# A change to a kernel

A Trainium2 kernel in Tile. Each change is traced through the code before it is run; then its result is given, and at the end why.

## The inputs

From the reference program:

~~~python
kernel_name = 'mk_macaron_d2_jaxref_r4_8c5c6d'
~~~

The reference program's inputs, by name, type and shape:

~~~text
L0_attn_x: float32 [8, 512, 256]
L0_attn_wq: float32 [256, 256]
L0_attn_wk: float32 [256, 256]
L0_attn_wv: float32 [256, 256]
L0_attn_in_proj_w: float32 [768, 256]
L0_attn_in_proj_b: float32 [768]
L0_attn_out_w: float32 [256, 256]
L0_attn_out_b: float32 [256]
L0_ffn_Wg: float32 [256, 8]
L0_ffn_W1: float32 [8, 256, 1024]
L0_ffn_b1: float32 [8, 1024]
L0_ffn_W2: float32 [8, 1024, 256]
L0_ffn_b2: float32 [8, 256]
L1_attn_w_q: float32 [16, 256, 64]
L1_attn_w_k: float32 [16, 256, 64]
L1_attn_w_v: float32 [16, 256, 64]
L1_attn_w_o: float32 [1024, 256]
L1_ffn_gate_w: float32 [16, 256]
L1_ffn_w1: float32 [16, 256, 128]
L1_ffn_w2: float32 [16, 128, 256]
L1_ffn_w3: float32 [16, 256, 128]
L1_ffn_ws1: float32 [256, 256]
L1_ffn_ws2: float32 [256, 256]
L1_ffn_ws3: float32 [256, 256]
~~~

## The kernel

This version passes the check below. Parts that the changes do not touch are left out, as marked.

~~~python
from contextlib import ExitStack
import numpy as np
import concourse.bass as bass
import concourse.tile as tile
from concourse import mybir
from concourse.masks import make_identity
F32 = mybir.dt.float32
BF16 = mybir.dt.bfloat16
I32 = mybir.dt.int32
AF = mybir.ActivationFunctionType
ALU = mybir.AluOpType
AX = mybir.AxisListType
PSUM = bass.MemoryType.PSUM
DRAM = bass.MemoryType.DRAM
P = 128
B, S, D = 8, 512, 256
NT = B * S
TT = NT // P
DC = D // P
QT = S // P
EPS = 1e-5
E0, FF = 8, 1024
K0 = NT * 2 // E0
ST = K0 // P
FC = FF // P
H0, HD0 = 16, 16
NEG = -1.0e30
H1, DK1 = 16, 64
E1, INTER, SHARED = 16, 128, 256
N_GROUPS, TOPK_GROUPS, TOPK = 4, 2, 4
CH = 512
def bc(ap, axis, n):
    shape = list(ap.shape)
    shape.insert(axis, n)
    return ap.unsqueeze(axis).to_broadcast(shape)
class Kernel:
    def __init__(self, ctx, tc, w):
        self.tc, self.nc, self.w = tc, tc.nc, w
        nc = self.nc
        self.const = const = ctx.enter_context(tc.tile_pool(name="const", bufs=1))
        resid = ctx.enter_context(tc.tile_pool(name="resid", bufs=1))
        self.dram = ctx.enter_context(tc.tile_pool(name="dram", bufs=1, space=DRAM))
        self.x = resid.tile([P, TT, D], F32, name="x")
# ... lines 44 to 46 left out
        self.ident = const.tile([P, P], F32, name="ident")
        make_identity(nc, self.ident)
        self.ones = const.tile([P, P], F32, name="ones")
        nc.gpsimd.memset(self.ones, 1.0)
        self.tri = const.tile([P, P], F32, name="tri")
# ... lines 52 to 55 left out
        self.ident_h = const.tile([P, P], BF16, name="ident_h")
        nc.vector.tensor_copy(self.ident_h, self.ident)
        causal = const.tile([P, P], F32, name="causal")
# ... lines 59 to 63 left out
        self.causal_h = const.tile([P, P], BF16, name="causal_h")
        nc.vector.tensor_copy(self.causal_h, causal)
        iota_i = const.tile([P, P], I32, name="iota_i")
        nc.gpsimd.iota(iota_i, pattern=[[1, P]], base=0, channel_multiplier=0)
        self.iota = const.tile([P, P], F32, name="iota")
        nc.vector.tensor_copy(self.iota, iota_i)
        tok_i = const.tile([P, TT], I32, name="tok_i")
        nc.gpsimd.iota(tok_i, pattern=[[P, TT]], base=0, channel_multiplier=1)
        self.tokid = const.tile([P, TT], F32, name="tokid")
        nc.vector.tensor_copy(self.tokid, tok_i)
        self.desc = const.tile([P, E1], F32, name="desc")
        nc.vector.tensor_scalar(self.desc, self.iota[:, 0:E1], -1.0, float(E1), ALU.mult, ALU.add)
        self.carry = const.tile([P, E0, TT], F32, name="carry")
        nc.vector.memset(self.carry, 1.0)
        nc.vector.memset(self.carry[:, :, 0:1], 0.0)
    def ln_stats(self, pool):
        nc = self.nc
        mv = pool.tile([P, TT, 2], F32, name="mv")
        rstd = pool.tile([P, TT], F32, name="rstd")
        G = 8
        for g in range(TT // G):
            ts = slice(g * G, g * G + G)
            st = pool.tile([P, G, 6], F32, name="bn", bufs=2)
            for i in range(G):
                nc.vector.bn_stats(st[:, i, :], self.x[:, g * G + i, :])
                nc.vector.bn_aggr(mv[:, g * G + i, :], st[:, i, :])
            ve = pool.tile([P, G], F32, name="ve", bufs=2)
            nc.vector.tensor_scalar(ve, mv[:, ts, 1], EPS, None, ALU.add)
            sd = pool.tile([P, G], F32, name="sd", bufs=2)
            nc.scalar.activation(sd, ve, AF.Sqrt)
            y = pool.tile([P, G], F32, name="y0", bufs=2)
            nc.vector.reciprocal(y, sd)
            u = pool.tile([P, G], F32, name="u0", bufs=2)
            nc.vector.tensor_tensor(u, y, y, ALU.mult)
            nc.vector.tensor_tensor(u, u, ve, ALU.mult)
            nc.vector.tensor_scalar(u, u, -0.5, 1.5, ALU.mult, ALU.add)
            nc.vector.tensor_tensor(rstd[:, ts], u, y, ALU.mult)
        return mv, rstd
    def ln_apply(self, stats, g, xn, xnT, psum, tag, bufs):
        nc = self.nc
        mv, rstd = stats
        for i in range(QT):
            t = g * QT + i
            nc.vector.tensor_scalar(
                xn[:, i, :], self.x[:, t, :], mv[:, t, 0:1], rstd[:, t : t + 1],
                ALU.subtract, ALU.mult,
            )
        for c in range(DC):
            tp = psum.tile([P, CH], F32, name="tp", tag=tag, bufs=bufs)
            for i in range(QT):
                nc.tensor.transpose(tp[:, i * P : i * P + P], xn[:, i, c * P : c * P + P], self.ident)
            self.evict(xnT[:, c, :], tp, c)
    def evict(self, out, in_, n):
        if n % 2:
            self.nc.scalar.copy(out, in_)
        else:
            self.nc.vector.tensor_copy(out, in_)
    def ffn0(self, n):
        with ExitStack() as ctx:
            self._ffn0(ctx, n)
    def _ffn0(self, ctx, n):
        nc, tc, w = self.nc, self.tc, self.w
        pool = ctx.enter_context(tc.tile_pool(name=f"f0_{n}", bufs=1))
        wpool = ctx.enter_context(tc.tile_pool(name=f"f0w_{n}", bufs=2))
        psum = ctx.enter_context(tc.tile_pool(name=f"f0p_{n}", bufs=2, space=PSUM))
        xn_d = self.dram.tile([NT, D], F32, name=f"xn_d{n}")
        acc_d = self.dram.tile([NT, D], F32, name=f"acc_d{n}")
        xn_rows = xn_d.rearrange("(t p) d -> p t d", p=P)
        acc_rows = acc_d.rearrange("(t p) d -> p t d", p=P)
        wg = pool.tile([P, DC, E0], F32, name="wg")
        nc.sync.dma_start(out=wg, in_=w["Wg"].rearrange("(c p) e -> p c e", p=P))
        b1 = pool.tile([P, E0, FC], F32, name="b1")
        nc.sync.dma_start(out=b1, in_=w["b1"].rearrange("p (e c) -> p e c", e=E0))
        b2 = pool.tile([1, E0, D], F32, name="b2")
# ... lines 138 to 141 left out
        s = pool.tile([P, E0, TT], F32, name="s")
        with tc.tile_pool(name=f"f0ln_{n}", bufs=3) as lnp:
            stats = self.ln_stats(pool)
            lg = psum.tile([P, TT, E0], F32, name="lg", tag="rt", bufs=1)
            for g in range(TT // QT):
                xn = lnp.tile([P, QT, D], F32, name="xn")
                xnT = lnp.tile([P, DC, CH], F32, name="xnT")
# ... lines 149 to 160 left out
        rt = ctx.enter_context(tc.tile_pool(name=f"f0r_{n}", bufs=1))
        shape = [P, E0, TT]
        def count(mask):
            r = rt.tile([P, E0], F32, name="r", bufs=2)
            nc.vector.tensor_reduce(r, mask, AX.X, ALU.add)
            cnt = psum.tile([P, E0], F32, name="cnt", tag="rt", bufs=1)
            nc.tensor.matmul(cnt, lhsT=self.ones, rhs=r, start=True, stop=True)
            return cnt
        thr = rt.tile([P, E0], F32, name="thr")
        nc.vector.memset(thr, 0.0)
        for bit in range(29, -1, -1):
            cand = rt.tile([P, E0], F32, name="cand", bufs=2)
# ... lines 173 to 175 left out
            ge = rt.tile(shape, F32, name="ge", bufs=2)
            nc.vector.tensor_tensor(ge, s, bc(cand, 2, TT), ALU.is_ge)
            cnt = count(ge)
            took = rt.tile([P, E0], F32, name="took", bufs=2)
            nc.vector.scalar_tensor_tensor(took, cnt, float(K0), cand, ALU.is_ge, ALU.mult)
            nc.vector.tensor_tensor(thr, thr, took, ALU.max)
        def prefix(out, mask):
            pp = psum.tile([P, 2, E0 * TT], F32, name="pp", tag="rt", bufs=1)
            flat = mask.rearrange("p e t -> p (e t)")
            nc.tensor.matmul(pp[:, 0, :], lhsT=self.tri, rhs=flat, start=True, stop=True)
            nc.tensor.matmul(pp[:, 1, :], lhsT=self.ones, rhs=flat, start=True, stop=True)
            inc = rt.tile([P, E0 * TT], F32, name="inc", bufs=2)
            nc.vector.tensor_tensor_scan(
                inc, self.carry.rearrange("p e t -> p (e t)"), pp[:, 1, :], 0.0, ALU.mult, ALU.add
            )
            nc.vector.tensor_tensor(inc, inc, pp[:, 1, :], ALU.subtract)
            nc.vector.tensor_tensor(out.rearrange("p e t -> p (e t)"), inc, pp[:, 0, :], ALU.add)
        sel = rt.tile(shape, F32, name="sel")
        nc.vector.tensor_tensor(sel, s, bc(thr, 2, TT), ALU.is_gt)
        eq = rt.tile(shape, F32, name="eq")
        nc.vector.tensor_tensor(eq, s, bc(thr, 2, TT), ALU.is_equal)
        need = rt.tile([P, E0], F32, name="need")
        nc.vector.tensor_scalar(need, count(sel), -1.0, float(K0), ALU.mult, ALU.add)
        pos = rt.tile(shape, F32, name="pos")
# ... lines 200 to 206 left out
        pos_i = rt.tile(shape, I32, name="pos_i")
        nc.vector.tensor_copy(pos_i, pos)
        part_i = rt.tile(shape, I32, name="part_i")
        nc.vector.tensor_scalar(part_i, pos_i, 7, None, ALU.arith_shift_right)
        hi = rt.tile(shape, F32, name="hi")
        nc.vector.tensor_copy(hi, part_i)
        part_j = rt.tile(shape, I32, name="part_j")
        nc.vector.tensor_scalar(part_j, pos_i, P - 1, None, ALU.bitwise_and)
        lo = rt.tile(shape, F32, name="lo")
        nc.vector.tensor_copy(lo, part_j)
        rows = rt.tile([P, E0, TT, 2 * ST], F32, name="rows")
        two = rows[:, :, :, ST : 2 * ST].rearrange("p e t c -> p (e t) c")
        hot = rt.tile([P, E0 * TT, ST], F32, name="hot")
# ... lines 220 to 228 left out
        idx = pool.tile([P, E0, ST], I32, name="idx")
        gate = pool.tile([P, E0, ST], F32, name="gate")
        act = ctx.enter_context(tc.tile_pool(name=f"f0a_{n}", bufs=2))
        def indices(e):
            ps = psum.tile([P, 2 * ST], F32, name="psI", tag="psI", bufs=1)
            for tb in range(TT // 8):
                hot_lo = act.tile([P, 8, P], F32, name="hot_lo")
# ... lines 236 to 238 left out
                for i in range(8):
                    t = tb * 8 + i
                    nc.tensor.matmul(
                        ps, lhsT=hot_lo[:, i, :], rhs=rows[:, e, t, :],
                        start=(t == 0), stop=(t == TT - 1),
                    )
            nc.vector.tensor_copy(idx[:, e, :], ps[:, 0:ST])
            nc.vector.tensor_scalar(gate[:, e, :], ps[:, ST : 2 * ST], 0.5, None, ALU.mult)
        def gather(e):
            exT = act.tile([P, DC, K0], F32, name="exT")
            for h in range(ST // QT):
                ex = act.tile([P, QT, D], F32, name="ex", bufs=3)
                for i in range(QT):
                    st = h * QT + i
                    nc.gpsimd.indirect_dma_start(
                        out=ex[:, i, :], out_offset=None, in_=xn_d[:, :],
                        in_offset=bass.IndirectOffsetOnAxis(ap=idx[:, e, st : st + 1], axis=0),
                        bounds_check=NT - 1, oob_is_err=True,
                    )
                for c in range(DC):
                    tp = psum.tile([P, CH], F32, name="tp", tag="tp")
                    for i in range(QT):
                        nc.tensor.transpose(tp[:, i * P : i * P + P], ex[:, i, c * P : c * P + P], self.ident)
                    nc.vector.tensor_copy(exT[:, c, h * CH : h * CH + CH], tp)
            return exT
        def weights(e):
            w1 = wpool.tile([P, DC, FF], F32, name="w1")
            nc.sync.dma_start(out=w1, in_=w["W1"][e].rearrange("(c p) f -> p c f", p=P))
            w2 = wpool.tile([P, FC, D], F32, name="w2")
            nc.sync.dma_start(out=w2, in_=w["W2"][e].rearrange("(c p) h -> p c h", p=P))
            return w1, w2
        def expert(e, exT, w1, w2):
            for h in range(K0 // CH):
                hid = act.tile([P, FC, CH], F32, name="hid")
                for f in range(FC):
                    hp = psum.tile([P, CH], F32, name="hp", tag="h")
                    for c in range(DC):
                        nc.tensor.matmul(
                            hp, lhsT=w1[:, c, f * P : f * P + P], rhs=exT[:, c, h * CH : h * CH + CH],
                            start=(c == 0), stop=(c == DC - 1),
                        )
                    nc.scalar.activation(hid[:, f, :], hp, AF.Gelu, bias=b1[:, e, f : f + 1])
                for i in range(QT):
                    st = h * QT + i
                    op = psum.tile([P, D], F32, name="op", tag="o")
                    nc.tensor.matmul(op, lhsT=self.ones[0:1, :], rhs=b2[:, e, :], start=True, stop=False)
                    for f in range(FC):
                        nc.tensor.matmul(
                            op, lhsT=hid[:, f, i * P : i * P + P], rhs=w2[:, f, :],
                            start=False, stop=(f == FC - 1),
                        )
                    ob = act.tile([P, D], F32, name="ob", bufs=4)
                    nc.vector.tensor_scalar(ob, op, gate[:, e, st : st + 1], None, ALU.mult)
                    nc.gpsimd.indirect_dma_start(
                        out=acc_d[:, :],
                        out_offset=bass.IndirectOffsetOnAxis(ap=idx[:, e, st : st + 1], axis=0),
                        in_=ob, in_offset=None,
                        bounds_check=NT - 1, oob_is_err=True, compute_op=ALU.add,
                    )
        wts = weights(0)
# ... lines 299 to 308 left out
        for g in range(4):
            ts = slice(g * 8, g * 8 + 8)
            nc.sync.dma_start(out=self.x[:, ts, :], in_=acc_rows[:, ts, :])
    def attend(self, units, epool, psum):
        nc = self.nc
        def products(n, nk, ex, values, done):
            for j in range(2):
                tp = psum.tile([P, CH], F32, name="tp", tag="m", bufs=3)
                for k in range(nk):
                    nc.tensor.transpose(tp[:, k * P : k * P + P], ex[:, j, k * P : k * P + P], self.ident)
                exT = epool.tile([P, CH], F32, name="eT", bufs=4)
                self.evict(exT[:, : nk * P], tp[:, : nk * P], n + j)
                for k in range(nk):
                    out, v = values(j, k)
                    nc.tensor.matmul(
                        out, lhsT=exT[:, k * P : k * P + P], rhs=v, start=(k == 0), stop=(k == nk - 1)
                    )
            done()
        pending = None
        for n, (scores, nk, sums, values, done) in enumerate(units):
            sp = psum.tile([P, 2, CH], F32, name="sp", tag="s", bufs=2)
            scores(sp)
            nmax = epool.tile([P, 2], F32, name="nmax", bufs=4)
            nc.vector.tensor_reduce(nmax, sp[:, :, : nk * P], AX.X, ALU.max, negate=True)
            ex = epool.tile([P, 2, CH], F32, name="ex", bufs=3)
            for j in range(2):
                nc.scalar.activation(
                    ex[:, j, : nk * P], sp[:, j, : nk * P], AF.Exp,
                    bias=nmax[:, j : j + 1], accum_out=sums[:, j : j + 1],
                )
            if pending is not None:
                products(*pending)
            pending = (n, nk, ex, values, done)
        products(*pending)
    def attn0(self):
        with ExitStack() as ctx:
            self._attn0(ctx)
    def _attn0(self, ctx):
        nc, tc, w = self.nc, self.tc, self.w
        pool = ctx.enter_context(tc.tile_pool(name="a0", bufs=1))
        work = ctx.enter_context(tc.tile_pool(name="a0w", bufs=2))
        epool = ctx.enter_context(tc.tile_pool(name="a0e", bufs=2))
        psum = ctx.enter_context(tc.tile_pool(name="a0p", bufs=1, space=PSUM))
        def load(name, cols):
            t = pool.tile([P, DC, cols], F32, name=f"{name}_sb")
            nc.sync.dma_start(out=t, in_=w[name].rearrange("(c p) o -> p c o", p=P))
            return t
        first = [load(x, D) for x in ("wqT", "wkT", "wvT")]
        cos = pool.tile([P, S], F32, name="cos_sb")
        nc.sync.dma_start(out=cos, in_=w["cosT"])
        sin = pool.tile([P, S], F32, name="sin_sb")
        nc.sync.dma_start(out=sin, in_=w["sinT"])
        NC = H0 // 4
        second = [load(x, NC * P) for x in ("wqiT", "wkiT")]
        bqk = pool.tile([P, 2, NC], F32, name="bqk_sb")
        nc.sync.dma_start(out=bqk, in_=w["bqk"].rearrange("p (a c) -> p a c", a=2))
        nc.vector.tensor_scalar(bqk[:, 0, :], bqk[:, 0, :], 1.0 / HD0**0.5, None, ALU.mult)
        wvi = load("wviT", D)
        bv = pool.tile([1, D], F32, name="bv_sb")
        nc.sync.dma_start(out=bv, in_=w["bv"])
        wo = load("owT", D)
        bo = pool.tile([1, D], F32, name="bo_sb")
        nc.sync.dma_start(out=bo, in_=w["bo"])
        stats = self.ln_stats(pool)
        def prepare(b):
            xn = work.tile([P, QT, D], F32, name="xn")
            xnT = work.tile([P, DC, CH], F32, name="xnT")
            self.ln_apply(stats, b, xn, xnT, psum, "m", 3)
            roped = []
            for n in range(3):
                halves = []
                for c in range(DC):
                    pp = psum.tile([P, CH], F32, name="pp", tag="m", bufs=3)
                    for k in range(DC):
                        nc.tensor.matmul(
                            pp, lhsT=first[n][:, k, c * P : c * P + P], rhs=xnT[:, k, :],
                            start=(k == 0), stop=(k == DC - 1),
                        )
                    xc = work.tile([P, CH], F32, name=f"xc{c}")
                    nc.vector.tensor_tensor(xc, pp, cos, ALU.mult)
                    xs = work.tile([P, CH], F32, name=f"xs{c}")
                    nc.vector.tensor_tensor(xs, pp, sin, ALU.mult)
                    halves.append((xc, xs))
                r = work.tile([P, DC, CH], F32, name=f"rope{n}")
                (ec, es), (oc, os_) = halves
                nc.gpsimd.tensor_tensor(r[:, 0, :], ec, os_, ALU.add)
                nc.gpsimd.tensor_tensor(r[:, 1, :], oc, es, ALU.subtract)
                roped.append(r)
            vh = work.tile([P, QT, D], F32, name="vh")
            for i in range(QT):
                pp = psum.tile([P, D], F32, name="pv", tag="m", bufs=3)
                nc.tensor.matmul(pp, lhsT=self.ones[0:1, :], rhs=bv, start=True, stop=False)
                for k in range(DC):
                    nc.tensor.matmul(
                        pp, lhsT=roped[2][:, k, i * P : i * P + P], rhs=wvi[:, k, :],
                        start=False, stop=(k == DC - 1),
                    )
                self.evict(vh[:, i, :], pp, i)
            return roped, vh
        def heads(roped, c):
            out = []
            for n in range(2):
                pp = psum.tile([P, CH], F32, name="pq", tag="m", bufs=3)
                for k in range(DC):
                    nc.tensor.matmul(
                        pp, lhsT=second[n][:, k, c * P : c * P + P], rhs=roped[n][:, k, :],
                        start=(k == 0), stop=(k == DC - 1),
                    )
                qk = work.tile([P, CH], F32, name=f"qk{n}", bufs=3)
                nc.scalar.activation(
                    qk, pp, AF.Identity, bias=bqk[:, n, c : c + 1], scale=(1.0 / HD0**0.5, 1.0)[n]
                )
                out.append(qk)
            return out
        def project(b, o):
            for i in range(QT):
                t = b * QT + i
                tp = psum.tile([P, DC, P], F32, name="tpo", tag="m", bufs=3)
                for c in range(DC):
                    nc.tensor.transpose(tp[:, c, :], o[:, i, c * P : c * P + P], self.ident)
                oT = work.tile([P, DC, P], F32, name="oT")
                nc.vector.tensor_copy(oT, tp)
                yp = psum.tile([P, D], F32, name="yp", tag="m", bufs=3)
                nc.tensor.matmul(yp, lhsT=self.ones[0:1, :], rhs=bo, start=True, stop=False)
                for c in range(DC):
                    nc.tensor.matmul(yp, lhsT=oT[:, c, :], rhs=wo[:, c, :], start=False, stop=(c == DC - 1))
                nc.vector.tensor_tensor(self.x[:, t, :], self.x[:, t, :], yp, ALU.add)
        def unit(b, c, qt, h, q, k, vh, op, sums, o):
            def scores(sp):
                cols = slice(qt * P, qt * P + P)
                for j in range(2):
                    r = slice(32 * (h + j), 32 * (h + j) + HD0)
                    nc.tensor.matmul(
                        sp[:, j, : (qt + 1) * P], lhsT=q[r, cols], rhs=k[r, : (qt + 1) * P],
                        start=True, stop=False,
                    )
                    nc.tensor.matmul(
                        sp[:, j, cols], lhsT=self.ident_h, rhs=self.causal_h, start=False, stop=True
                    )
            def values(j, kt):
                at = (4 * c + h + j) * HD0
                return op[:, qt, h + j, :], vh[:, kt, at : at + HD0]
            def done():
                if qt < QT - 1 or h == 0:
                    return
                rec = work.tile([P, QT, 4], F32, name="rec", bufs=3)
                nc.vector.reciprocal(rec, sums)
                nc.vector.tensor_tensor(
                    o[:, :, 4 * c * HD0 : 4 * (c + 1) * HD0].rearrange("p q (h d) -> p q h d", h=4),
                    op, bc(rec, 3, HD0), ALU.mult,
                )
                if c == NC - 1:
                    project(b, o)
            return scores, qt + 1, sums[:, qt, h : h + 2], values, done
        def units():
            nxt = prepare(0)
            for b in range(B):
                roped, vh = nxt
                o = work.tile([P, QT, D], F32, name="o")
                qk = heads(roped, 0)
                for c in range(NC):
                    q, k = qk
                    op = psum.tile([P, QT, 4, HD0], F32, name="op", tag="o", bufs=1)
                    sums = work.tile([P, QT, 4], F32, name="sums", bufs=3)
                    for qt in range(QT):
                        for h in (0, 2):
                            yield unit(b, c, qt, h, q, k, vh, op, sums, o)
                        if qt == 1 and c < NC - 1:
                            qk = heads(roped, c + 1)
                    if c == 1 and b < B - 1:
                        nxt = prepare(b + 1)
        self.attend(units(), epool, psum)
    def attn1(self):
        with ExitStack() as ctx:
            self._attn1(ctx)
    def _attn1(self, ctx):
        nc, tc, w = self.nc, self.tc, self.w
        pool = ctx.enter_context(tc.tile_pool(name="a1", bufs=1))
        work = ctx.enter_context(tc.tile_pool(name="a1w", bufs=2))
        epool = ctx.enter_context(tc.tile_pool(name="a1e", bufs=2))
        psum = ctx.enter_context(tc.tile_pool(name="a1p", bufs=1, space=PSUM))
        HK = H1 * DK1
        NC = HK // P
        def load(name):
            t = pool.tile([P, DC, HK], F32, name=f"{name}_sb")
            nc.sync.dma_start(out=t, in_=w[name].rearrange("(c p) o -> p c o", p=P))
            return t
        wv, wq, wk = load("w_v"), load("w_q"), load("w_k")
        wo = pool.tile([P, NC, D], F32, name="w_o_sb")
        nc.sync.dma_start(out=wo, in_=w["w_o"].rearrange("(c p) d -> p c d", p=P))
        stats = self.ln_stats(pool)
        def prepare(b):
            xn = work.tile([P, QT, D], F32, name="xn")
            xnT = work.tile([P, DC, CH], F32, name="xnT")
            self.ln_apply(stats, b, xn, xnT, psum, "m", 3)
            rows = self.x[:, b * QT : b * QT + QT, :]
            nc.gpsimd.tensor_tensor(rows, rows, xn, ALU.add)
            v = work.tile([P, QT, HK], F32, name="v")
            for i in range(QT):
                for h in range(HK // CH):
                    pp = psum.tile([P, CH], F32, name="pv", tag="m", bufs=3)
                    for k in range(DC):
                        nc.tensor.matmul(
                            pp, lhsT=xnT[:, k, i * P : i * P + P], rhs=wv[:, k, h * CH : h * CH + CH],
                            start=(k == 0), stop=(k == DC - 1),
                        )
                    self.evict(v[:, i, h * CH : h * CH + CH], pp, h)
            return xnT, v
        def heads(xnT, c):
            out = []
            for n, wt in enumerate((wq, wk)):
                pp = psum.tile([P, CH], F32, name="pq", tag="m", bufs=3)
                for k in range(DC):
                    nc.tensor.matmul(
                        pp, lhsT=wt[:, k, c * P : c * P + P], rhs=xnT[:, k, :],
                        start=(k == 0), stop=(k == DC - 1),
                    )
                qk = work.tile([P, CH], F32, name=f"qk{n}", bufs=3)
                if n == 0:
                    nc.scalar.mul(qk, pp, 1.0 / DK1**0.5)
                else:
                    nc.vector.tensor_copy(qk, pp)
                out.append(qk)
            return out
        def project(b, z):
            for i in range(QT):
                t = b * QT + i
                zT = work.tile([P, NC, P], F32, name="zT")
                for g in range(NC // 4):
                    tp = psum.tile([P, 4, P], F32, name="tpz", tag="m", bufs=3)
                    for c in range(4):
                        at = (g * 4 + c) * P
                        nc.tensor.transpose(tp[:, c, :], z[:, i, at : at + P], self.ident)
                    self.evict(zT[:, g * 4 : g * 4 + 4, :], tp, g)
                yp = psum.tile([P, D], F32, name="yp", tag="m", bufs=3)
                for c in range(NC):
                    nc.tensor.matmul(yp, lhsT=zT[:, c, :], rhs=wo[:, c, :], start=(c == 0), stop=(c == NC - 1))
                nc.vector.tensor_tensor(self.x[:, t, :], self.x[:, t, :], yp, ALU.add)
        def unit(b, c, qt, q, k, v, op, sums, z):
            def scores(sp):
                for j in range(2):
                    r = slice(DK1 * j, DK1 * j + DK1)
                    nc.tensor.matmul(
                        sp[:, j, :], lhsT=q[r, qt * P : qt * P + P], rhs=k[r, :], start=True, stop=True
                    )
            def values(j, kt):
                at = (2 * c + j) * DK1
                return op[:, qt, j, :], v[:, kt, at : at + DK1]
            def done():
                if qt < QT - 1:
                    return
                rec = work.tile([P, QT, 2], F32, name="rec", bufs=3)
                nc.vector.reciprocal(rec, sums)
                nc.vector.tensor_tensor(
                    z[:, :, c * P : c * P + P].rearrange("p q (h d) -> p q h d", h=2),
                    op, bc(rec, 3, DK1), ALU.mult,
                )
                if c == NC - 1:
                    project(b, z)
            return scores, QT, sums[:, qt, :], values, done
        def units():
            nxt = prepare(0)
            for b in range(B):
                xnT, v = nxt
                z = work.tile([P, QT, HK], F32, name="z", bufs=1)
                qk = heads(xnT, 0)
                for c in range(NC):
                    q, k = qk
                    op = psum.tile([P, QT, 2, DK1], F32, name="op", tag="o", bufs=1)
                    sums = work.tile([P, QT, 2], F32, name="sums", bufs=3)
                    for qt in range(QT):
                        yield unit(b, c, qt, q, k, v, op, sums, z)
                        if qt == 1 and c < NC - 1:
                            qk = heads(xnT, c + 1)
                    if c == NC // 2 and b < B - 1:
                        nxt = prepare(b + 1)
        self.attend(units(), epool, psum)
    def ffn1(self, n, out=None):
        with ExitStack() as ctx:
            self._ffn1(ctx, n, out)
    def topk(self, pool, vals, n, k):
        nc = self.nc
        shape = [P, TT, n]
        left = pool.tile(shape, F32, name=f"left{n}")
        nc.vector.tensor_copy(left, vals)
        sel = pool.tile(shape, F32, name=f"sel{n}")
        for r in range(k):
            m = pool.tile([P, TT], F32, name="m", bufs=2)
            nc.vector.tensor_reduce(m, left, AX.X, ALU.max)
            rank = pool.tile(shape, F32, name=f"rank{n}")
            nc.vector.tensor_tensor(rank, left, bc(m, 2, n), ALU.is_equal)
            nc.vector.tensor_tensor(rank, rank, bc(self.desc[:, 0:n], 1, TT), ALU.mult)
            m = pool.tile([P, TT], F32, name="m", bufs=2)
# ... lines 602 to 612 left out
    def _ffn1(self, ctx, n, out):
        nc, tc, w = self.nc, self.tc, self.w
        pool = ctx.enter_context(tc.tile_pool(name=f"f1_{n}", bufs=1))
        work = ctx.enter_context(tc.tile_pool(name=f"f1w_{n}", bufs=2))
        psum = ctx.enter_context(tc.tile_pool(name=f"f1p_{n}", bufs=1, space=PSUM))
        gw = pool.tile([P, DC, E1], F32, name="gw")
        nc.sync.dma_start(out=gw, in_=w["gate_wT"].rearrange("(c p) e -> p c e", p=P))
        w1 = pool.tile([P, E1, DC, INTER], F32, name="w1_sb")
        w3 = pool.tile([P, E1, DC, INTER], F32, name="w3_sb")
        w2 = pool.tile([P, E1, D], F32, name="w2_sb")
# ... lines 623 to 627 left out
        SC = SHARED // P
        ws1 = pool.tile([P, DC, SHARED], F32, name="ws1_sb")
        nc.sync.dma_start(out=ws1, in_=w["ws1"].rearrange("(c p) i -> p c i", p=P))
        ws3 = pool.tile([P, DC, SHARED], F32, name="ws3_sb")
        nc.sync.dma_start(out=ws3, in_=w["ws3"].rearrange("(c p) i -> p c i", p=P))
        ws2 = pool.tile([P, SC, D], F32, name="ws2_sb")
        nc.sync.dma_start(out=ws2, in_=w["ws2"].rearrange("(c p) d -> p c d", p=P))
        stats = self.ln_stats(pool)
        xnT = [pool.tile([P, DC, CH], F32, name=f"xnT{g}") for g in range(NT // CH)]
        lg = psum.tile([P, TT, E1], F32, name="lg", tag="lg")
        for g in range(NT // CH):
            xn = work.tile([P, QT, D], F32, name="xn")
# ... lines 640 to 646 left out
        coef = pool.tile([P, TT, E1], F32, name="coef")
        m = pool.tile([P, TT], F32, name="m", bufs=2)
# ... lines 649 to 651 left out
        m = pool.tile([P, TT], F32, name="m", bufs=2)
# ... lines 653 to 655 left out
        GS = E1 // N_GROUPS
        grouped = coef.rearrange("p t (g j) -> p (t g) j", g=N_GROUPS)
        best = pool.tile([P, TT, N_GROUPS], F32, name="best")
        nc.vector.tensor_reduce(best.rearrange("p t g -> p (t g)"), grouped, AX.X, ALU.max)
        gmask = self.topk(pool, best, N_GROUPS, TOPK_GROUPS)
        masked = pool.tile([P, TT, E1], F32, name="masked")
# ... lines 662 to 667 left out
        def hidden(g, wa, wb):
            hs = []
            for wt in (wa, wb):
                hp = psum.tile([P, CH], F32, name="hp", tag="h", bufs=4)
                for c in range(DC):
                    nc.tensor.matmul(hp, lhsT=wt[:, c, :], rhs=xnT[g][:, c, :], start=(c == 0), stop=(c == DC - 1))
                hs.append(hp)
            sg = work.tile([P, CH], F32, name="sg")
            nc.scalar.activation(sg, hs[0], AF.Silu)
            a = work.tile([P, CH], F32, name="a", bufs=4)
            nc.vector.tensor_tensor(a, sg, hs[1], ALU.mult)
            return a
        def outputs(g, a, rhs, e):
            for i in range(QT):
                t = g * QT + i
                yp = psum.tile([P, D], F32, name="yp", tag="y", bufs=3)
                for c, (at, wt) in enumerate(zip(a, rhs)):
                    nc.tensor.matmul(
                        yp, lhsT=at[:, i * P : i * P + P], rhs=wt, start=(c == 0), stop=(c == len(a) - 1)
                    )
                nc.vector.scalar_tensor_tensor(
                    self.x[:, t, :], yp, 0.5 if e is None else coef[:, t, e : e + 1], self.x[:, t, :],
                    ALU.mult, ALU.add,
                )
# ... lines 692 to 709 left out
        if out is not None:
            self.store(out_rows, pending[0])
    def store(self, rows, g):
        ts = slice(g * QT, g * QT + QT)
        self.nc.sync.dma_start(out=rows[:, ts, :], in_=self.x[:, ts, :])
def tile_kernel(tc, w, out):
    with ExitStack() as ctx:
        k = Kernel(ctx, tc, w)
        k.ffn0(0)
        k.attn0()
        k.ffn0(1)
        k.ffn1(0)
        k.attn1()
        k.ffn1(1, out)
def rope_tables():
    i = np.arange(D // 2, dtype=np.float32)
    theta = np.power(np.float32(10000.0), np.float32(-2.0) * (i - np.float32(1.0)) / np.float32(D))
    ang = np.arange(S, dtype=np.float32)[:, None] * theta.astype(np.float32)[None, :]
    return np.ascontiguousarray(np.cos(ang).T), np.ascontiguousarray(np.sin(ang).T)
def layouts(i):
    perm = np.concatenate([np.arange(0, D, 2), np.arange(1, D, 2)])
    in_w, in_b = i["L0_attn_in_proj_w"], i["L0_attn_in_proj_b"]
    def padded(rows):
        r = rows.reshape(H0, HD0, -1)
        out = np.zeros((H0, 32, r.shape[2]), rows.dtype)
        out[:, :HD0] = r
        return out.reshape(H0 * 32, -1)
    cos, sin = rope_tables()
    bq, bk, bv = in_b[:D], in_b[D : 2 * D], in_b[2 * D :]
    bqk = [padded(b[:, None]).reshape(H0 // 4, P).T for b in (bq, bk)]
# ... lines 740 to 770 left out
def program(arrays, body):
    import concourse.bacc as bacc
    nc = bacc.Bacc("TRN2", target_bir_lowering=False, num_devices=1)
    w = {
        name: nc.dram_tensor(f"in_{name}", a.shape, mybir.dt.from_np(a.dtype), kind="ExternalInput").ap()
        for name, a in arrays.items()
    }
    out = nc.dram_tensor("out_0", (NT, D), F32, kind="ExternalOutput").ap()
    with tile.TileContext(nc) as tc:
        body(tc, w, out)
    return nc
def kernel(**inputs):
    from concourse.bass_utils import run_bass_kernel_spmd
    arrays = {k: np.ascontiguousarray(v) for k, v in layouts({k: np.asarray(v) for k, v in inputs.items()}).items()}
    nc = program(arrays, tile_kernel)
    r = run_bass_kernel_spmd(nc, [{f"in_{k}": v for k, v in arrays.items()}], core_ids=[0])
    return r.results[0]["out_0"].reshape(B, S, D)
~~~

## The check

Each version is built for the chip and then run in the instruction-level simulator with its race detector on. The run must end, and the outputs must be finite and agree with the reference within bounds. A version can fail by a data race, a semaphore race, a deadlock, NaN or inf, wrong values, a read of memory that it has not written, or a refusal by the build. The simulator fills memory that was never written with NaN and refuses most reads of bytes that still belong to an earlier tile. Tile gives a tile its slot at its first write; tiles of one tag take their slots in the order in which the code first writes them, while other ready work may be reordered; a deadlock over slots is found when the kernel is built. The race detector takes semaphore waits and drains, with what follows from them, as order. Queue order serves between TensorE's matmuls and transposes, except in the row-tile case below; on another engine it does not order a compute instruction's write after an earlier compute instruction's read, whatever the distance. It also counts as data races, when nothing orders them, two engines on one PSUM bank and 32-partition quadrant, reads included; two matmuls from different row tiles of one tiling mode into one bank and quadrant; and two Pool instructions in which different Q7 cores both read or both write the same 16 partitions, the cores being counted from each operand's start partition. A wait on an engine's compute instruction covers its earlier compute instructions. Most reads of SBUF or PSUM bytes last written under another tensor's name are refused, padding included.

## Change 1, to the kernel above

~~~diff
--- before.py
+++ after.py
@@ -347,8 +347,9 @@
         nc, tc, w = self.nc, self.tc, self.w
         pool = ctx.enter_context(tc.tile_pool(name="a0", bufs=1))
         work = ctx.enter_context(tc.tile_pool(name="a0w", bufs=2))
-        epool = ctx.enter_context(tc.tile_pool(name="a0e", bufs=2))
         psum = ctx.enter_context(tc.tile_pool(name="a0p", bufs=1, space=PSUM))
+        NC = H0 // 4
+        N = B * NC
         def load(name, cols):
             t = pool.tile([P, DC, cols], F32, name=f"{name}_sb")
             nc.sync.dma_start(out=t, in_=w[name].rearrange("(c p) o -> p c o", p=P))
@@ -358,126 +359,242 @@
         nc.sync.dma_start(out=cos, in_=w["cosT"])
         sin = pool.tile([P, S], F32, name="sin_sb")
         nc.sync.dma_start(out=sin, in_=w["sinT"])
-        NC = H0 // 4
         second = [load(x, NC * P) for x in ("wqiT", "wkiT")]
         bqk = pool.tile([P, 2, NC], F32, name="bqk_sb")
         nc.sync.dma_start(out=bqk, in_=w["bqk"].rearrange("p (a c) -> p a c", a=2))
+        wvi = load("wviT", D)
+        wo = load("owT", D)
+        bv = pool.tile([P, D], F32, name="bv_sb")
+        nc.sync.dma_start(out=bv, in_=w["bv"].to_broadcast([P, D]))
+        bo = pool.tile([P, D], F32, name="bo_sb")
+        nc.sync.dma_start(out=bo, in_=w["bo"].to_broadcast([P, D]))
         nc.vector.tensor_scalar(bqk[:, 0, :], bqk[:, 0, :], 1.0 / HD0**0.5, None, ALU.mult)
-        wvi = load("wviT", D)
-        bv = pool.tile([1, D], F32, name="bv_sb")
-        nc.sync.dma_start(out=bv, in_=w["bv"])
-        wo = load("owT", D)
-        bo = pool.tile([1, D], F32, name="bo_sb")
-        nc.sync.dma_start(out=bo, in_=w["bo"])
+        lane = pool.tile([P, 1], I32, name="lane")
+        nc.gpsimd.iota(lane, pattern=[[0, 1]], base=0, channel_multiplier=1)
+        nc.vector.tensor_scalar(lane, lane, 31, None, ALU.bitwise_and)
+        unit_row = pool.tile([P, 1], F32, name="unit_row")
+        nc.vector.tensor_scalar(unit_row, lane, float(HD0), None, ALU.is_equal)
+        nc.vector.tensor_scalar(bqk[:, 1, :], bqk[:, 1, :], unit_row, None, ALU.add)
+        mask = pool.tile([P, S], F32, name="mask")
+        nc.gpsimd.memset(mask, 0.0)
+        nc.gpsimd.affine_select(
+            out=mask[:, S - P :], in_=mask[:, S - P :], compare_op=ALU.is_ge, fill=NEG,
+            base=0, pattern=[[-1, P]], channel_multiplier=1,
+        )
+        tops = []
+        for i in range(2):
+            t = pool.tile([P, QT, 4, 32], F32, name=f"top{i}")
+            nc.gpsimd.memset(t, 0.0)
+            tops.append(t)
         stats = self.ln_stats(pool)
+        seq, chunk = {}, {}
         def prepare(b):
-            xn = work.tile([P, QT, D], F32, name="xn")
-            xnT = work.tile([P, DC, CH], F32, name="xnT")
-            self.ln_apply(stats, b, xn, xnT, psum, "m", 3)
-            roped = []
-            for n in range(3):
-                halves = []
-                for c in range(DC):
-                    pp = psum.tile([P, CH], F32, name="pp", tag="m", bufs=3)
+            st = seq[b] = {}
+            def norm(c):
+                def run():
+                    mv, rstd = stats
+                    if c == 0:
+                        st["xn"] = work.tile([P, QT, D], F32, name="xn")
+                        st["xnT"] = work.tile([P, DC, CH], F32, name="xnT")
+                        for i in range(QT):
+                            t = b * QT + i
+                            nc.vector.tensor_scalar(
+                                st["xn"][:, i, :], self.x[:, t, :], mv[:, t, 0:1], rstd[:, t : t + 1],
+                                ALU.subtract, ALU.mult,
+                            )
+                        rows = self.x[:, b * QT : b * QT + QT, :]
+                        nc.gpsimd.tensor_tensor(rows, rows, bc(bo, 1, QT), ALU.add)
+                    tp = psum.tile([P, CH], F32, name="tp", tag="m", bufs=1)
+                    for i in range(QT):
+                        nc.tensor.transpose(
+                            tp[:, i * P : i * P + P], st["xn"][:, i, c * P : c * P + P], self.ident
+                        )
+                    nc.scalar.copy(st["xnT"][:, c, :], tp)
+                return run
+            def rope(n, c):
+                def run():
+                    pp = psum.tile([P, CH], F32, name="pp", tag="m", bufs=1)
                     for k in range(DC):
                         nc.tensor.matmul(
-                            pp, lhsT=first[n][:, k, c * P : c * P + P], rhs=xnT[:, k, :],
+                            pp, lhsT=first[n][:, k, c * P : c * P + P], rhs=st["xnT"][:, k, :],
                             start=(k == 0), stop=(k == DC - 1),
                         )
                     xc = work.tile([P, CH], F32, name=f"xc{c}")
                     nc.vector.tensor_tensor(xc, pp, cos, ALU.mult)
                     xs = work.tile([P, CH], F32, name=f"xs{c}")
                     nc.vector.tensor_tensor(xs, pp, sin, ALU.mult)
-                    halves.append((xc, xs))
-                r = work.tile([P, DC, CH], F32, name=f"rope{n}")
-                (ec, es), (oc, os_) = halves
-                nc.gpsimd.tensor_tensor(r[:, 0, :], ec, os_, ALU.add)
-                nc.gpsimd.tensor_tensor(r[:, 1, :], oc, es, ALU.subtract)
-                roped.append(r)
-            vh = work.tile([P, QT, D], F32, name="vh")
-            for i in range(QT):
-                pp = psum.tile([P, D], F32, name="pv", tag="m", bufs=3)
-                nc.tensor.matmul(pp, lhsT=self.ones[0:1, :], rhs=bv, start=True, stop=False)
-                for k in range(DC):
+                    st["half", c] = (xc, xs)
+                    if c == 1:
+                        r = st["rope", n] = work.tile([P, DC, CH], F32, name=f"rope{n}")
+                        (ec, es), (oc, os_) = st["half", 0], st["half", 1]
+                        nc.gpsimd.tensor_tensor(r[:, 0, :], ec, os_, ALU.add)
+                        nc.gpsimd.tensor_tensor(r[:, 1, :], oc, es, ALU.subtract)
+                return run
+            def value(i):
+                def run():
+                    if i == 0:
+                        st["v"] = work.tile([P, QT, H0, 32], F32, name="v")
+                        nc.gpsimd.memset(st["v"][:, :, :, HD0:], 1.0)
+                    pp = psum.tile([P, D], F32, name="pv", tag="m", bufs=1)
+                    for k in range(DC):
+                        nc.tensor.matmul(
+                            pp, lhsT=st["rope", 2][:, k, i * P : i * P + P], rhs=wvi[:, k, :],
+                            start=(k == 0), stop=(k == DC - 1),
+                        )
+                    nc.vector.tensor_tensor(
+                        st["v"][:, i, :, :HD0], pp.rearrange("p (h d) -> p h d", h=H0),
+                        bv.rearrange("p (h d) -> p h d", h=H0), ALU.add,
+                    )
+                return run
+            return (
+                [norm(c) for c in range(DC)]
+                + [rope(n, c) for n in (2, 0, 1) for c in range(DC)]
+                + [value(i) for i in range(QT)]
+            )
+        def heads(n):
+            b, c = divmod(n, NC)
+            ch = chunk[n] = {}
+            def side(a):
+                def run():
+                    pp = psum.tile([P, CH], F32, name="pq", tag="m", bufs=1)
+                    for k in range(DC):
+                        nc.tensor.matmul(
+                            pp, lhsT=second[a][:, k, c * P : c * P + P], rhs=seq[b]["rope", a][:, k, :],
+                            start=(k == 0), stop=(k == DC - 1),
+                        )
+                    t = ch[a] = work.tile([P, CH], F32, name=f"qk{a}", bufs=3)
+                    nc.scalar.activation(
+                        t, pp, AF.Identity, bias=bqk[:, a, c : c + 1], scale=(1.0 / HD0**0.5, 1.0)[a]
+                    )
+                return run
+            return [side(0), side(1)]
+        def top(n, qt):
+            ch, q, k = chunk[n], chunk[n][0], chunk[n][1]
+            wd = (qt + 1) * P
+            for u in range(2):
+                sp = psum.tile([P, 2, CH], F32, name="sp", tag="s", bufs=3)
+                for j in range(2):
+                    r = slice(32 * (2 * u + j), 32 * (2 * u + j) + HD0)
                     nc.tensor.matmul(
-                        pp, lhsT=roped[2][:, k, i * P : i * P + P], rhs=wvi[:, k, :],
-                        start=False, stop=(k == DC - 1),
-                    )
-                self.evict(vh[:, i, :], pp, i)
-            return roped, vh
-        def heads(roped, c):
-            out = []
-            for n in range(2):
-                pp = psum.tile([P, CH], F32, name="pq", tag="m", bufs=3)
-                for k in range(DC):
-                    nc.tensor.matmul(
-                        pp, lhsT=second[n][:, k, c * P : c * P + P], rhs=roped[n][:, k, :],
-                        start=(k == 0), stop=(k == DC - 1),
-                    )
-                qk = work.tile([P, CH], F32, name=f"qk{n}", bufs=3)
-                nc.scalar.activation(
-                    qk, pp, AF.Identity, bias=bqk[:, n, c : c + 1], scale=(1.0 / HD0**0.5, 1.0)[n]
+                        sp[:, j, :wd], lhsT=q[r, qt * P : qt * P + P], rhs=k[r, :wd], start=True, stop=True
+                    )
+                for j in range(2):
+                    junk = work.tile([P, CH], F32, name="junk")
+                    nc.vector.tensor_tensor_reduce(
+                        out=junk[:, :wd], in0=sp[:, j, :wd], in1=mask[:, S - wd :], scale=1.0, scalar=NEG,
+                        op0=ALU.add, op1=ALU.max,
+                        accum_out=tops[n % 2][:, qt, 2 * u + j, HD0 : HD0 + 1],
+                    )
+        def lower(n):
+            tp = psum.tile([P, CH], F32, name="tpm", tag="m", bufs=1)
+            for qt in range(QT):
+                nc.tensor.transpose(
+                    tp[:, qt * P : qt * P + P], tops[n % 2][:, qt].rearrange("p h d -> p (h d)"), self.ident
                 )
-                out.append(qk)
-            return out
-        def project(b, o):
-            for i in range(QT):
-                t = b * QT + i
-                tp = psum.tile([P, DC, P], F32, name="tpo", tag="m", bufs=3)
-                for c in range(DC):
-                    nc.tensor.transpose(tp[:, c, :], o[:, i, c * P : c * P + P], self.ident)
-                oT = work.tile([P, DC, P], F32, name="oT")
-                nc.vector.tensor_copy(oT, tp)
-                yp = psum.tile([P, D], F32, name="yp", tag="m", bufs=3)
-                nc.tensor.matmul(yp, lhsT=self.ones[0:1, :], rhs=bo, start=True, stop=False)
-                for c in range(DC):
-                    nc.tensor.matmul(yp, lhsT=oT[:, c, :], rhs=wo[:, c, :], start=False, stop=(c == DC - 1))
-                nc.vector.tensor_tensor(self.x[:, t, :], self.x[:, t, :], yp, ALU.add)
-        def unit(b, c, qt, h, q, k, vh, op, sums, o):
-            def scores(sp):
-                cols = slice(qt * P, qt * P + P)
-                for j in range(2):
-                    r = slice(32 * (h + j), 32 * (h + j) + HD0)
-                    nc.tensor.matmul(
-                        sp[:, j, : (qt + 1) * P], lhsT=q[r, cols], rhs=k[r, : (qt + 1) * P],
-                        start=True, stop=False,
-                    )
-                    nc.tensor.matmul(
-                        sp[:, j, cols], lhsT=self.ident_h, rhs=self.causal_h, start=False, stop=True
-                    )
-            def values(j, kt):
-                at = (4 * c + h + j) * HD0
-                return op[:, qt, h + j, :], vh[:, kt, at : at + HD0]
-            def done():
-                if qt < QT - 1 or h == 0:
-                    return
+            nc.vector.tensor_tensor(chunk[n][0], chunk[n][0], tp, ALU.subtract)
+        def exps(n, kt, u):
+            ch, q, k = chunk[n], chunk[n][0], chunk[n][1]
+            wd = (QT - kt) * P
+            sp = psum.tile([P, 2, CH], F32, name="st", tag="s", bufs=3)
+            for j in range(2):
+                r = slice(32 * (2 * u + j), 32 * (2 * u + j) + HD0 + 1)
+                nc.tensor.matmul(
+                    sp[:, j, :wd], lhsT=k[r, kt * P : kt * P + P], rhs=q[r, kt * P :], start=True, stop=True
+                )
+            ex = ch["ex", kt, u] = work.tile([P, 2, CH], F32, name="ex", bufs=6)
+            nc.scalar.activation(ex[:, :, :wd], sp[:, :, :wd], AF.Exp)
+            nc.gpsimd.affine_select(
+                out=ex[:, :, :P], in_=ex[:, :, :P], compare_op=ALU.is_ge, fill=0.0,
+                base=0, pattern=[[0, 2], [1, P]], channel_multiplier=-1,
+            )
+        def products(n, kt):
+            b, c = divmod(n, NC)
+            ch = chunk[n]
+            wd = (QT - kt) * P
+            if kt == 0:
+                ch["z"] = psum.tile([P, CH], F32, name="z", tag="z", bufs=1)
+            for h in range(4):
+                nc.tensor.matmul(
+                    ch["z"][32 * h : 32 * h + 32, kt * P :], lhsT=seq[b]["v"][:, kt, 4 * c + h, :],
+                    rhs=ch["ex", kt, h // 2][:, h % 2, :wd], start=(kt == 0), stop=(kt == QT - 1),
+                )
+        def divide(n):
+            b, c = divmod(n, NC)
+            if c == 0:
+                seq[b]["o"] = work.tile([P, QT, D], F32, name="o")
+            zs = work.tile([P, CH], F32, name="zs")
+            nc.scalar.copy(zs, chunk[n]["z"])
+            def run():
+                tp = psum.tile([P, QT, 4, 32], F32, name="tpz", tag="m", bufs=1)
+                for qt in range(QT):
+                    nc.tensor.transpose(
+                        tp[:, qt].rearrange("p h d -> p (h d)"), zs[:, qt * P : qt * P + P], self.ident
+                    )
                 rec = work.tile([P, QT, 4], F32, name="rec", bufs=3)
-                nc.vector.reciprocal(rec, sums)
+                nc.vector.reciprocal(rec, tp[:, :, :, HD0])
                 nc.vector.tensor_tensor(
-                    o[:, :, 4 * c * HD0 : 4 * (c + 1) * HD0].rearrange("p q (h d) -> p q h d", h=4),
-                    op, bc(rec, 3, HD0), ALU.mult,
+                    seq[b]["o"][:, :, 4 * c * HD0 : 4 * (c + 1) * HD0].rearrange("p q (h d) -> p q h d", h=4),
+                    tp[:, :, :, :HD0], bc(rec, 3, HD0), ALU.mult,
                 )
+            return [run]
+        def project(b):
+            def side(i):
+                def run():
+                    t = b * QT + i
+                    o = seq[b]["o"]
+                    tp = psum.tile([P, DC, P], F32, name="tpo", tag="m", bufs=1)
+                    for c in range(DC):
+                        nc.tensor.transpose(tp[:, c, :], o[:, i, c * P : c * P + P], self.ident)
+                    oT = work.tile([P, DC, P], F32, name="oT")
+                    nc.scalar.copy(oT, tp)
+                    seq[b]["oT", i] = oT
+                return run
+            def out(i):
+                def run():
+                    t = b * QT + i
+                    yp = psum.tile([P, D], F32, name="yp", tag="m", bufs=1)
+                    for c in range(DC):
+                        nc.tensor.matmul(
+                            yp, lhsT=seq[b]["oT", i][:, c, :], rhs=wo[:, c, :], start=(c == 0), stop=(c == DC - 1)
+                        )
+                    nc.vector.tensor_tensor(self.x[:, t, :], self.x[:, t, :], yp, ALU.add)
+                return run
+            return [f(i) for i in range(QT) for f in (side, out)]
+        with tc.manual_schedule(engines={mybir.EngineType.PE}):
+            for piece in prepare(0) + heads(0) + heads(1):
+                piece()
+            for qt in (3, 2, 1, 0):
+                top(0, qt)
+            fill, later, coming = [], [], prepare(1)
+            for n in range(N):
+                b, c = divmod(n, NC)
+                if c == 2 and b + 2 < B:
+                    coming = prepare(b + 2)
+                lower(n)
+                fill += later
+                later = []
+                take = len(coming) if c == 1 else 3
+                fill, coming = fill + coming[:take], coming[take:]
+                if n + 2 < N:
+                    fill += heads(n + 2)
+                for kt in range(QT):
+                    if n + 1 < N:
+                        top(n + 1, QT - 1 - kt)
+                    exps(n, kt, 0)
+                    if kt > 0:
+                        products(n, kt - 1)
+                    elif fill:
+                        fill.pop(0)()
+                    exps(n, kt, 1)
+                    left = QT - kt
+                    for _ in range(-(-len(fill) // left)):
+                        fill.pop(0)()
+                products(n, QT - 1)
+                later = divide(n)
                 if c == NC - 1:
-                    project(b, o)
-            return scores, qt + 1, sums[:, qt, h : h + 2], values, done
-        def units():
-            nxt = prepare(0)
-            for b in range(B):
-                roped, vh = nxt
-                o = work.tile([P, QT, D], F32, name="o")
-                qk = heads(roped, 0)
-                for c in range(NC):
-                    q, k = qk
-                    op = psum.tile([P, QT, 4, HD0], F32, name="op", tag="o", bufs=1)
-                    sums = work.tile([P, QT, 4], F32, name="sums", bufs=3)
-                    for qt in range(QT):
-                        for h in (0, 2):
-                            yield unit(b, c, qt, h, q, k, vh, op, sums, o)
-                        if qt == 1 and c < NC - 1:
-                            qk = heads(roped, c + 1)
-                    if c == 1 and b < B - 1:
-                        nxt = prepare(b + 1)
-        self.attend(units(), epool, psum)
+                    later += project(b)
+            for piece in later:
+                piece()
     def attn1(self):
         with ExitStack() as ctx:
             self._attn1(ctx)
~~~

### Trace

1. The diff, hunk by hunk.
- Hunk 1 drops pool `epool` and defines `NC` = 4 and `N` = 32.
- Hunk 2, setup: `bv`, `bo` become [128, 256] broadcast loads. New tiles are `lane`, `unit_row`, `mask`, `top0`, `top1`. `bqk[:, 1, :]` is altered.
- `prepare`: `bo` is added to `self.x`, `v` is [128, 4, 16, 32], tag "m" goes to bufs=1.
- `top`, `lower`, `exps`: tag "s" bufs=3, `junk`, `ex` bufs=6.
- `products`, `divide`, `project`: tag "z", `zs`, `o`, `oT`.
- The driver loop runs under `tc.manual_schedule`. `attend` is no longer called here.

2. PSUM: "m" takes 1 bank (largest tile 2 KiB), "s" 3 × 2 = 6, "z" 1. The total is 8 of 8 banks, so it fits.

3. SBUF per partition, in KiB.
- `x` 32; const about 5 (its left-out lines are not counted).
- `a0`: `first` 6, cos/sin 4, `second` 8, `wvi`/`wo` 4, `bv`/`bo` 2, `mask` 2, tops 4, stats about 1, giving 31.
- `a0w`: `xn` 8, `xnT` 8, xc/xs 16, rope 24, `v` 16, qk 12, `junk` 4, `ex` 24, `zs` 4, `o` 8, `oT` 2, giving 126.
- The sum is about 194, against roughly 208 usable in the Trainium skill, "SBUF — State Buffer". The margin is 14 KiB.

4. Does row 16 of each 32-row block carry the maximum correctly?
- `padded` zeroes rows 16..31 and `bqk` is built through it. The layout lines for `wqiT`/`wkiT` are left out.
- `unit_row` is 1 where `lane & 31 == 16`. With a padded weight, k row 32h+16 is 0 + 1 and q row 32h+16 is 0.
- `top` writes `tops[...][:, qt, 2*u+j, 16]`. The other columns hold the `memset` 0.
- `lower` transposes, so row 32h+16 holds the maximum per query column, and the subtract leaves −max there. Rows 0..15 lose 0.
- `exps` contracts 17 rows and yields k·q − max.
- `top` reads only 16 rows and is traced before `lower(n)` rewrites q.

5. Masks. `mask[:, S - wd:]` puts the triangular block on the last 128 columns, the diagonal for `qt`. It keeps p − j ≥ 0, meaning key ≤ query. In `exps` partitions are keys and `rhs=q[r, kt*P:]` starts at the diagonal. The select keeps j − p ≥ 0. Both agree with causality.

6. Can `Exp` overflow? It runs on the diagonal block before `affine_select` fills 0. A masked score above the masked maximum by about 88 gives inf in `ex`. Query 0 has a single legal key and is the most exposed. The scores come from layer-normed rows through two projections, scaled by 1/4. The input scale is not printed, so this stays possible and is not shown.

7. Accumulation in `z`.
- At kt=0, four matmuls with `start=True` write partitions 0, 32, 64 and 96 onward, columns 0..511.
- The Trainium skill, "PSUM — Partial Sum Buffer", states that a first matmul clears the bits of the bank only on the quadrants it writes, and that groups in different quadrants are independent. Each h owns one quadrant.
- kt=1, 2, 3 add onto columns 128.., 256.., 384.., where the bits are set.
- All four use 128 rows, hence one row tile.
- `zs` copies 128 × 512 values, all written at kt=0.
- `v[..., HD0:]` is memset to 1, so row 32h+16 is the sum that `tp[:, :, :, HD0]` reads. It includes exp(0), so the reciprocal is finite.

8. Row tiles in "s". Within a tile, j=0 and j=1 are separate banks. Per kt up to four tiles share three slots, so a bank can see different row tiles in turn: top u=0, then for instance exps u=1 in the same slot. The new tile gets the slot at release, which follows the `tensor_tensor_reduce` or `activation` reader, and that reader waited on the earlier matmul. A semaphore chain therefore separates the two writes.

9. The driver by hand. `prepare` gives 12 pieces.
- n=0 takes 3 of `prepare(1)` and n=1 takes the other 9. `heads(4)` at n=2 finds `rope0` and `rope1` of b=1 written.
- n=2 starts `prepare(2)` with norm0, norm1, rope(2,0). n=3 runs rope(2,1), (0,0), (0,1). n=4 runs rope(1,0), (1,1), value0. n=5 runs the rest. `heads(8)` comes at n=6.
- The last call is `prepare(7)` at n=22, finished at n=25. `heads(28)` comes at n=26.
- At kt=3 `left` is 1, so `fill` empties every trip. `top(n+1)` thus finds `chunk[n+1]`, filled in trip n−1.
- After n=31 the closing loop runs `divide(31)` and `project(7)`.

10. Does any slot wait on a later reader?
- `rope0` of b=2 (n=3) takes b=0's slot, last read by `heads(3)` at n=1.
- `v` of b=2 (n=4) follows `products(3, 3)`.
- qk for n+2 reuses n−1's slot, last read in `exps(n-1, 3, 1)`.
- `ex` has at most three unconsumed tiles in program order, with six slots.
- `o` of b=1 is first written at n=5, after `project(0)` at n=4.
- Each "m" tile is read inside its own piece. `z` is freed by the `zs` copy, traced before the next `products`.
- `tops[(n+1) % 2]` is rewritten after `lower(n-1)` read it.
Every release precedes the next first write in program order, so no cycle forms.

11. Moved biases. `rows + bo` on GpSimd is traced after `ln_stats` and after the four `xn` reads of the same rows, so normalisation sees the old `x`. It runs once per b. `bv` is added at eviction. The removed ones-matmuls took no needed start along, since each group now opens with `start=(k == 0)` or `start=(c == 0)`.

12. Operand legality. GpSimd touches only SBUF, and every GpSimd operand starts at partition 0, so the cores keep their own partitions. Each VectorE instruction has at most one PSUM input. The Trainium skill does not say whether the builder accepts `tensor_tensor_reduce` with add/max, or an fp32 matmul writing at partition 96. These remain open and give no finding.

13. Weighing. No fault is certain from the printed lines. First met, if real, would be a refusal of one of the calls in step 12. Next would be the overflow of step 6, which needs large scores. The riskiest new access is the four-group accumulation in bank `z`, closed by `ch["z"][32 * h : 32 * h + 32, kt * P :]` with `start=(kt == 0)`. The forecast is a pass, with moderate confidence.

Verdict before the run: it passes the check (chance of passing: 56 in 100).

### Result

The version produced NaN or inf.

~~~text
NonfiniteError: dt.float32@st_3482_set:[[1024, 128], [1, 1024]]_acted has 77 nonfinite elements, 0.058746337890625%
~~~

## Trying a fix

Step 6 found it: `st` is the tile `exps` gives `AF.Exp`, and 77 of its 128 × 1024 elements (0.0587%) are nonfinite afterwards. `affine_select` comes too late. The repair must mask the diagonal block in PSUM before `Exp`, with the transposed causal block; likely `causal_h` holds it untransposed.

~~~diff
--- before.py
+++ after.py
@@ -500,5 +500,8 @@
                 r = slice(32 * (2 * u + j), 32 * (2 * u + j) + HD0 + 1)
                 nc.tensor.matmul(
-                    sp[:, j, :wd], lhsT=k[r, kt * P : kt * P + P], rhs=q[r, kt * P :], start=True, stop=True
+                    sp[:, j, :wd], lhsT=k[r, kt * P : kt * P + P], rhs=q[r, kt * P :], start=True, stop=False
+                )
+                nc.tensor.matmul(
+                    sp[:, j, :P], lhsT=self.causal_h, rhs=self.ident_h, start=False, stop=True
                 )
             ex = ch["ex", kt, u] = work.tile([P, 2, CH], F32, name="ex", bufs=6)
~~~

With `lhsT=self.causal_h` and `rhs=self.ident_h` the added block is the transposed mask, so keys after the query receive about -1e30 and `Exp` gives 0; legal scores gain 0. The first kernel already followed narrow score matmuls with a 128-row mask matmul in the same bank. No tile is added. Remaining risks are the left-out lines of `causal` and a later race or wrong value hidden until now. A pass is likely. Chance of passing: 82 in 100.

The patched version passed the check.

The pass confirms that no nonfinite value is left and that the outputs agree; the patched version was not run on a chip. The patch cures the overflow. It gives back 512 mask matmuls, as many as the first kernel's `scores` issued, and likely leaves `affine_select` redundant (not run; the lines that fill `causal` are left out). "The repair must mask" is too strong: clamping the diagonal block at 0 would also bound `Exp`. `attn1` has no mask to mend.

## Why change 1 failed

The deciding rule comes from the check: inf that an activation such as `Exp` puts out fails, even where a later fill discards it. The first kernel was protected by the `causal_h` matmul, which came ahead of both the maximum and the `Exp`.

On a chip the select would overwrite exactly those entries before `products` reads them, so likely only the checker objects (not run).

The trace in hindsight. Step 6 reached the cause and dropped it: "The input scale is not printed, so this stays possible and is not shown." Step 13 then ranked it behind unsupported build refusals and forecast a pass. The scale is indeed not printed, but the code showed that the change removed the protection: the deleted matmul with `rhs=self.causal_h` masked before `Exp`, while the new `exps` masks after it. That left 8 × 16 × 4 diagonal blocks of 8128 unbounded entries each, about 4.2 million, where one inf fails the check. That weighed toward a failure by inf. The refusals of step 12 did not occur; the patched version keeps those calls, and also the accumulation in `z` that step 13 called the riskiest new access. Step 10's count of at most three unconsumed `ex` tiles holds.

To carry over. When a change moves a mask from before the `Exp` to after it while the subtracted maximum covers only unmasked keys, check what bounds the masked entries going into the `Exp`. With no bound in the code, whether it overflows depends on the inputs; count that against a pass rather than trusting an unseen input scale.
